# A change to a kernel

A Trainium2 kernel in Tile for eight cores. Each change is traced through the code before it is run; then its result is given, and at the end why.

## The kernel

This version passes the check below.

~~~python
from concourse import bass, mybir
F32 = mybir.dt.float32
F16 = mybir.dt.float16
BF16 = mybir.dt.bfloat16
I32 = mybir.dt.int32
U32 = mybir.dt.uint32
ACT = mybir.ActivationFunctionType
OP = mybir.AluOpType
ENG = mybir.EngineType
C = 288
KT = 3
KR = 96
NH = 16
HD = 18
NE = 4
HID = 1152
HT = 9
SHIFT = 40.0
SM = HD ** -0.5
GRP = ((0, 6), (6, 6), (12, 4))
GOF = {h: (g, h - h0) for g, (h0, n) in enumerate(GRP) for h in range(h0, h0 + n)}
def input_shard_spec():
    return {"x": ("core_a", None, None), "cond_1152": ("core_a", None)}
def kernel(tc, ins, outs):
    nc = tc.nc
    out = outs[0]
    x, cond = ins["x"], ins["cond_1152"]
    w_ad, b_ad = ins["L0_cond_w_adaln"], ins["L0_cond_b_adaln"]
    w_qkv, b_qkv = ins["L0_cond_w_qkv"], ins["L0_cond_b_qkv"]
    w_pr, b_pr = ins["L0_cond_w_proj"], ins["L0_cond_b_proj"]
    w_gt = ins["L0_cond_w_gate"]
    w1, b1 = ins["L0_cond_w1"], ins["L0_cond_b1"]
    w2, b2 = ins["L0_cond_w2"], ins["L0_cond_b2"]
    def row(ap1d):
        return ap1d.rearrange("(o n) -> o n", o=1)
    def kr(t):
        return 97 if t == 0 else 96
    with (
        tc.sbuf_pool(name="cst", bufs=1) as cst,
        tc.sbuf_pool(name="wk", bufs=2) as wk,
        tc.sbuf_pool(name="pp", bufs=6) as pp,
        tc.psum_pool(name="ps", bufs=2) as ps,
        tc.manual_schedule(engines={ENG.PE, ENG.Activation, ENG.DVE, ENG.Pool, ENG.SP}),
    ):
        def work(name="w"):
            return ps.tile([128, 512], F32, name=name, tag="w", bufs=3)
        pid = nc.sync.partition_id()
        xs = cst.tile([128, 4, 2, C], BF16, name="xs")
        xr = x.rearrange("o t c -> (o t) c")
        for j in range(4):
            off = ((pid + j) % 4) * 256
            nc.sync.dma_start(
                out=xs[:, j], in_=xr[bass.ds(off, 256), :].rearrange("(p i) c -> p i c", p=128)
            )
        ccol = cst.tile([96, KT], BF16, name="ccol")
        nc.scalar.dma_start(out=ccol[:], in_=cond.rearrange("o (t k) -> k (o t)", k=96))
        wad = cst.tile([97, KT, 6 * C], BF16, name="wad")
        wadv = w_ad.rearrange("(t k) n -> k t n", k=KR)
        nc.scalar.dma_start(out=wad[0:96, :, 0 : 2 * C], in_=wadv[:, :, 0 : 2 * C])
        wq = cst.tile([97, KT, 3 * C], BF16, name="wq")
        wqv = w_qkv.rearrange("(t k) n -> k t n", k=KR)
        nc.scalar.dma_start(out=wq[0:96, :, 0 : 2 * C], in_=wqv[:, :, 0 : 2 * C])
        nshift = cst.tile([128, 1], F32, name="nshift")
        nc.vector.memset(nshift[:], -SHIFT)
        ident = cst.tile([128, 128], F16, name="ident")
        nc.gpsimd.memset(ident[:], 1.0)
        nc.gpsimd.affine_select(
            out=ident[:], in_=ident[:], compare_op=OP.is_equal, fill=0.0, base=0,
            pattern=[[-1, 128]], channel_multiplier=1,
        )
        mask = cst.tile([108, 6], F32, name="mask")
        nc.gpsimd.memset(mask[:], 1.0)
        nc.gpsimd.affine_select(
            out=mask[:], in_=mask[:], compare_op=OP.is_ge, fill=0.0, base=0,
            pattern=[[-HD, 6]], channel_multiplier=1,
        )
        nc.gpsimd.affine_select(
            out=mask[:], in_=mask[:], compare_op=OP.is_ge, fill=0.0, base=HD - 1,
            pattern=[[HD, 6]], channel_multiplier=-1,
        )
        nc.gpsimd.dma_start(out=wad[96:97, 0, :], in_=row(b_ad))
        nc.gpsimd.dma_start(out=wq[96:97, 0, :], in_=row(b_qkv))
        nc.scalar.dma_start(out=wq[0:96, :, 2 * C : 3 * C], in_=wqv[:, :, 2 * C : 3 * C])
        nc.sync.dma_start(out=wad[0:96, :, 2 * C : 6 * C], in_=wadv[:, :, 2 * C : 6 * C])
        wp = cst.tile([97, KT, C], BF16, name="wp")
        nc.sync.dma_start(out=wp[0:96], in_=w_pr.rearrange("(t k) n -> k t n", k=KR))
        wg = cst.tile([96, KT, NE], BF16, name="wg")
        w1s = [cst.tile([97, KT, HID], BF16, name=f"w1_{e}") for e in range(NE)]
        w2s = [cst.tile([128, HT, C], BF16, name=f"w2_{e}") for e in range(NE)]
        b2s = cst.tile([1, NE, C], BF16, name="b2s")
        nc.sync.dma_start(out=wg[:], in_=w_gt.rearrange("(t k) n -> k t n", k=KR))
        for e in range(NE):
            nc.sync.dma_start(out=w1s[e][0:96], in_=w1[e].rearrange("(t k) n -> k t n", k=KR))
        for e in range(NE):
            nc.sync.dma_start(out=w2s[e][:], in_=w2[e].rearrange("(p j) n -> p j n", p=128))
        ones1 = cst.tile([1, 128], BF16, name="ones1")
        nc.vector.memset(ones1[:], 1.0)
        scol = cst.tile([97, KT, 128], F16, name="scol")
        nc.vector.memset(scol[96:97, 0, :], 1.0)
        hT = [cst.tile([97, KT, 256], F16, name=f"hT{j}") for j in range(4)]
        xnT = [cst.tile([97, KT, 128], F16, name=f"xnT{i}") for i in range(2)]
        aT = [cst.tile([97, KT, 128], F16, name=f"aT{i}") for i in range(2)]
        v_sb = [cst.tile([128, NH, HD + 1], F16, name=f"v{tt}") for tt in range(8)]
        iota4 = cst.tile([128, NE], F32, name="iota4")
        for j in range(4):
            nc.vector.memset(hT[j][96:97, 0, :], 1.0)
        zz = cst.tile([128, NH * (HD + 1)], F16, name="zz")
        nc.vector.memset(zz[:], 0.0)
        def late_consts():
            for tt in range(8):
                nc.gpsimd.memset(v_sb[tt][:, :, HD : HD + 1], 1.0)
            nc.gpsimd.dma_start(out=wp[96:97, 0, :], in_=row(b_pr))
            for i in range(2):
                nc.gpsimd.memset(xnT[i][96:97, 0, :], 1.0)
                nc.gpsimd.memset(aT[i][96:97, 0, :], 1.0)
            for e in range(NE):
                nc.gpsimd.memset(iota4[:, e : e + 1], float(e))
            for e in range(NE):
                nc.gpsimd.dma_start(out=w1s[e][96:97, 0, :], in_=b1[e : e + 1, :])
            nc.gpsimd.dma_start(out=b2s[:], in_=b2.rearrange("(o e) n -> o e n", o=1))
        modc = cst.tile([96, 4, KT], F32, name="modc")
        scc = cst.tile([97, KT], F16, name="scc")
        nc.vector.memset(scc[96:97], 1.0)
        def silu():
            sth = wk.tile([96, KT], F32, name="sth")
            nc.scalar.activation(out=sth[:], in_=ccol[:], func=ACT.Tanh, scale=0.5)
            sth2 = wk.tile([96, KT], F32, name="sth2")
            nc.vector.tensor_scalar(out=sth2[:], in0=sth[:], scalar1=0.5, scalar2=0.5, op0=OP.mult, op1=OP.add)
            nc.vector.tensor_mul(out=scc[0:96], in0=sth2[:], in1=ccol[:])
        def mod_cols(parts, slot, name):
            pm = work(name)
            n = len(parts)
            for a, part in enumerate(parts):
                for ch in range(KT):
                    for t in range(KT):
                        c0 = part * C + ch * 96
                        nc.tensor.matmul(
                            pm[0:96, a * KT + ch : a * KT + ch + 1],
                            lhsT=wad[0 : kr(t), t, c0 : c0 + 96], rhs=scc[0 : kr(t), t : t + 1],
                            start=(t == 0), stop=(t == KT - 1),
                        )
            nc.vector.tensor_copy(out=modc[:, slot : slot + n], in_=pm[0:96, 0 : n * KT].rearrange("p (a t) -> p a t", a=n))
            nc.vector.tensor_scalar_add(out=modc[:, slot + 1], in0=modc[:, slot + 1], scalar1=1.0)
        half = cst.tile([128, 2], F32, name="half")
        nc.vector.memset(half[:], -0.5)
        euler = cst.tile([128, 1], F32, name="euler")
        nc.vector.memset(euler[:], 2.718281828459045)
        def rsqrt(y, v):
            nc.gpsimd.tensor_scalar(out=y, in0=v, scalar1=1e-6, scalar2=None, op0=OP.add)
            nc.gpsimd.tensor_tensor(out=y, in0=y, in1=half[:, 0 : y.shape[1]], op=OP.pow)
        xhs = {}
        def ln_stats(j):
            mv = wk.tile([128, 2, 2], F32, name=f"mv{j}", tag="mv")
            for i in range(2):
                st = wk.tile([128, 6], F32, name=f"st{j}{i}", tag="st")
                nc.vector.bn_stats(out=st[:], in_=xs[:, j, i])
                nc.vector.bn_aggr(out=mv[:, i], in_=st[:])
            y = wk.tile([128, 2], F32, name=f"rs{j}", tag="rs")
            rsqrt(y[:], mv[:, :, 1])
            xh = wk.tile([128, 2, C], F16, name=f"xh{j}", tag="xh")
            for i in range(2):
                eng = nc.vector if j == 0 else nc.gpsimd
                eng.tensor_scalar(out=xh[:, i], in0=xs[:, j, i], scalar1=mv[:, i, 0:1], scalar2=y[:, i : i + 1], op0=OP.subtract, op1=OP.mult)
            xhs[j] = xh
        pts = {}
        def ln_trans(j):
            xh = xhs[j]
            pt = ps.tile([96, KT, 256], F16, name=f"pt{j}", tag="w", bufs=3)
            for t in range(KT):
                for i in range(2):
                    nc.tensor.transpose(pt[:, t, i * 128 : (i + 1) * 128], xh[:, i, t * 96 : (t + 1) * 96], ident[:])
            pts[j] = pt
        def ln_mod(j):
            pt = pts[j]
            for t in range(KT):
                o = hT[j][0:96, t]
                if j == 0 and t != 1:
                    nc.scalar.activation(out=o, in_=pt[:, t], func=ACT.Identity, scale=modc[:, 1, t : t + 1], bias=modc[:, 0, t : t + 1])
                else:
                    nc.vector.tensor_scalar(out=o, in0=pt[:, t], scalar1=modc[:, 1, t : t + 1], scalar2=modc[:, 0, t : t + 1], op0=OP.mult, op1=OP.add)
        kT = [cst.tile([108, 3, 256], F16, name=f"kT{j}") for j in range(4)]
        qs = cst.tile([108, 3, 128], F16, name="qs")
        qbd = [[cst.tile([108, n, 128], F16, name=f"qbd{i}{g}") for g, (h0, n) in enumerate(GRP)] for i in range(2)]
        def qk_mm(base, g, j, dst):
            h0, n = GRP[g]
            c0 = base + h0 * HD
            for t in range(KT):
                nc.tensor.matmul(dst, lhsT=wq[0 : kr(t), t, c0 : c0 + n * HD], rhs=hT[j][0 : kr(t), t], start=(t == 0), stop=(t == KT - 1))
        def q_group(g):
            h0, n = GRP[g]
            m = n * HD
            pq = work(f"pq{g}")
            qk_mm(0, g, 0, pq[0:m, 0:256])
            src = pq[0:m, 0:128].unsqueeze(1)
            nc.vector.tensor_mul(
                out=qbd[0][g][0:m, 0:4], in0=src.broadcast_to([m, 4, 128]),
                in1=mask[0:m, 0:4].unsqueeze(2).broadcast_to([m, 4, 128]),
            )
            for h in range(4, n):
                if g == 0:
                    nc.scalar.activation(out=qbd[0][g][0:m, h], in_=pq[0:m, 0:128], func=ACT.Copy, scale=mask[0:m, h : h + 1])
                else:
                    nc.vector.tensor_scalar(out=qbd[0][g][0:m, h], in0=pq[0:m, 0:128], scalar1=mask[0:m, h : h + 1], scalar2=None, op0=OP.mult)
            nc.vector.tensor_copy(out=qs[0:m, g], in_=pq[0:m, 128:256])
        def q_late(g):
            h0, n = GRP[g]
            m = n * HD
            for h in range(n):
                nc.gpsimd.tensor_scalar(out=qbd[1][g][0:m, h], in0=qs[0:m, g], scalar1=mask[0:m, h : h + 1], scalar2=None, op0=OP.mult)
        def k_groups(gs, j):
            pk = work(f"pk{gs[0]}{j}")
            for a, g in enumerate(gs):
                m = GRP[g][1] * HD
                qk_mm(C, g, j, pk[0:m, a * 256 : a * 256 + 256])
            m = GRP[gs[0]][1] * HD
            nc.vector.tensor_copy(out=kT[j][0:m, gs[0] : gs[0] + len(gs)], in_=pk[0:m, 0 : 256 * len(gs)].rearrange("p (a n) -> p a n", n=256))
        def v_tile(tt):
            j, i = divmod(tt, 2)
            pv = work(f"pv{tt}")
            for t in range(KT):
                nc.tensor.matmul(pv[:, 0:C], lhsT=hT[j][0 : kr(t), t, i * 128 : (i + 1) * 128], rhs=wq[0 : kr(t), t, 2 * C : 3 * C], start=(t == 0), stop=(t == KT - 1))
            nc.vector.tensor_copy(out=v_sb[tt][:, :, 0:HD], in_=pv[:, 0:C].rearrange("p (h d) -> p h d", h=NH))
        gbc = cst.tile([128, 2, C], F32, name="gbc")
        wpg = cst.tile([97, KT, C], F16, name="wpg")
        def mod_rows(a, part):
            pg = work(f"pg{a}")
            for t in range(KT):
                nc.tensor.matmul(pg[:, 0:C], lhsT=scol[0 : kr(t), t], rhs=wad[0 : kr(t), t, part * C : (part + 1) * C], start=(t == 0), stop=(t == KT - 1))
            nc.vector.tensor_copy(out=gbc[:, a], in_=pg[:, 0:C])
        def scale_wp():
            for t in range(KT):
                nc.gpsimd.tensor_mul(out=wpg[0 : kr(t), t], in0=wp[0 : kr(t), t], in1=gbc[0 : kr(t), 0])
        tiles = [(i, h, kt) for i in range(2) for c in range(4) for g in range(3) for kt in (2 * c, 2 * c + 1)
                 for h in range(GRP[g][0], GRP[g][0] + GRP[g][1])]
        NU = len(tiles) // 8
        s_t, p_t = {}, {}
        def scores(u):
            s = ps.tile([128, 2, 4, 128], F32, name=f"s{u}", tag="s", bufs=2)
            tl = tiles[u * 8 : u * 8 + 8]
            for bk in range(2):
                b = tl[bk * 4 : bk * 4 + 4]
                a = 0
                while a < 4:
                    i, h, kt = b[a]
                    g, hl = GOF[h]
                    n = 1
                    while a + n < 4 and b[a + n][2] == kt and GOF[b[a + n][1]][0] == g and b[a + n][1] == h + n:
                        n += 1
                    m = GRP[g][1] * HD
                    nc.tensor.matmul(
                        s[:, bk, a : a + n].rearrange("p a q -> p (a q)"),
                        lhsT=kT[kt // 2][0:m, g, (kt % 2) * 128 : (kt % 2) * 128 + 128],
                        rhs=qbd[i][g][0:m, hl : hl + n].rearrange("p a q -> p (a q)"),
                        start=True, stop=True,
                    )
                    a += n
            s_t[u] = s
        def expu(u):
            p = pp.tile([128, 8, 128], BF16, name=f"p{u}", tag="p")
            nc.scalar.activation(out=p[:], in_=s_t.pop(u)[:].rearrange("p b a q -> p (b a) q"), func=ACT.Exp, scale=SM, bias=nshift[:])
            p_t[u] = p
        po = {}
        def zero_mm(dst, start):
            nc.tensor.matmul(dst[:].rearrange("p h d -> p (h d)"), lhsT=zz[:, 0:128], rhs=zz[:], start=start, stop=not start)
        def pvu(u):
            p = p_t.pop(u)
            for a, (i, h, kt) in enumerate(tiles[u * 8 : u * 8 + 8]):
                first = i not in po
                if first:
                    po[i] = ps.tile([128, NH, HD + 1], F32, name=f"po{i}", tag="o", bufs=1)
                    zero_mm(po[i], True)
                nc.tensor.matmul(po[i][:, h], lhsT=p[:, a], rhs=v_sb[kt][:, h], start=False, stop=False)
            if (h, kt) == (NH - 1, 7):
                zero_mm(po[i], False)
        x1 = cst.tile([128, 2, C], F32, name="x1")
        cw = cst.tile([128, 2, NE], F32, name="cw")
        st8 = {}
        def norm_o(i):
            rl = wk.tile([128, NH], F32, name=f"rl{i}", tag="rl")
            nc.vector.reciprocal(out=rl[:], in_=po[i][:, :, HD])
            at = wk.tile([128, C], F16, name=f"at{i}", tag="at")
            nc.vector.tensor_mul(
                out=at[:].rearrange("p (h d) -> p h d", h=NH), in0=po[i][:, :, 0:HD],
                in1=rl[:].unsqueeze(2).broadcast_to([128, NH, HD]),
            )
            st8["at", i] = at
        def at_T(i):
            pt = ps.tile([96, KT, 128], F16, name=f"pat{i}", tag="w", bufs=3)
            for t in range(KT):
                nc.tensor.transpose(pt[:, t], st8["at", i][:, t * 96 : (t + 1) * 96], ident[:])
            nc.vector.tensor_copy(out=aT[i][0:96], in_=pt[:])
        def proj(i):
            pj = work(f"pj{i}")
            for t in range(KT):
                nc.tensor.matmul(pj[:, 0:C], lhsT=aT[i][0 : kr(t), t], rhs=wpg[0 : kr(t), t], start=(t == 0), stop=(t == KT - 1))
            nc.vector.tensor_add(out=x1[:, i], in0=pj[:, 0:C], in1=xs[:, 0, i])
            st = wk.tile([128, 6], F32, name=f"st2{i}", tag="st")
            nc.vector.bn_stats(out=st[:], in_=x1[:, i])
            mv = wk.tile([128, 2], F32, name=f"mv2{i}", tag="mv2")
            nc.vector.bn_aggr(out=mv[:], in_=st[:])
            y = wk.tile([128, 1], F32, name=f"y2{i}", tag="y2")
            rsqrt(y[:], mv[:, 1:2])
            xh = wk.tile([128, C], F16, name=f"xh2{i}", tag="xh2")
            nc.vector.tensor_scalar(out=xh[:], in0=x1[:, i], scalar1=mv[:, 0:1], scalar2=y[:], op0=OP.subtract, op1=OP.mult)
            st8["xh", i] = xh
        def xn_T(i):
            pt = ps.tile([96, KT, 128], F16, name=f"pt2{i}", tag="w", bufs=3)
            for t in range(KT):
                nc.tensor.transpose(pt[:, t], st8["xh", i][:, t * 96 : (t + 1) * 96], ident[:])
            for t in range(KT):
                nc.vector.tensor_scalar(out=xnT[i][0:96, t], in0=pt[:, t], scalar1=modc[:, 3, t : t + 1], scalar2=modc[:, 2, t : t + 1], op0=OP.mult, op1=OP.add)
        def gate_mm(i):
            pg = work(f"pgt{i}")
            for t in range(KT):
                nc.tensor.matmul(pg[:, 0:NE], lhsT=xnT[i][0:96, t], rhs=wg[:, t], start=(t == 0), stop=(t == KT - 1))
            lg = wk.tile([128, 8], F32, name=f"lg{i}", tag="lg")
            nc.vector.memset(lg[:], -3.0e38)
            nc.vector.tensor_copy(out=lg[:, 0:NE], in_=pg[:, 0:NE])
            m8 = wk.tile([128, 8], F32, name=f"m8{i}", tag="m8")
            nc.vector.max(out=m8[:], in_=lg[:])
            ix = wk.tile([128, 8], U32, name=f"ix{i}", tag="ix")
            nc.vector.max_index(out=ix[:], in_max=m8[:], in_values=lg[:])
            d = wk.tile([128, 1], F32, name=f"d{i}", tag="d")
            nc.vector.tensor_sub(out=d[:], in0=m8[:, 1:2], in1=m8[:, 0:1])
            ex = wk.tile([128, 1], F32, name=f"ex{i}", tag="ex")
            nc.gpsimd.tensor_tensor(out=ex[:], in0=euler[:], in1=d[:], op=OP.pow)
            ixf = wk.tile([128, 2], F32, name=f"ixf{i}", tag="ixf")
            nc.vector.tensor_copy(out=ixf[:], in_=ix[:, 0:2])
            st8["g", i] = (ixf, ex)
        def gate_fin(i):
            ixf, ex = st8["g", i]
            w = wk.tile([128, 2], F32, name=f"gw{i}", tag="gw")
            nc.vector.tensor_scalar(out=w[:, 0:1], in0=ex[:], scalar1=1.0, scalar2=None, op0=OP.add)
            nc.vector.reciprocal(out=w[:, 0:1], in_=w[:, 0:1])
            nc.vector.tensor_mul(out=w[:, 1:2], in0=w[:, 0:1], in1=ex[:])
            m0 = wk.tile([128, NE], F32, name=f"gm{i}", tag="gm")
            nc.vector.tensor_scalar(out=m0[:], in0=iota4[:], scalar1=ixf[:, 0:1], scalar2=w[:, 0:1], op0=OP.is_equal, op1=OP.mult)
            nc.vector.tensor_scalar(out=cw[:, i], in0=iota4[:], scalar1=ixf[:, 1:2], scalar2=w[:, 1:2], op0=OP.is_equal, op1=OP.mult)
            nc.vector.tensor_add(out=cw[:, i], in0=cw[:, i], in1=m0[:])
        pre = [cst.tile([128, 4, 128], F16, name=f"pre{b}") for b in range(9)]
        hm = [[cst.tile([128, HT, 128], F16, name=f"hm{i}{e}") for e in range(NE)] for i in range(2)]
        def w1_block(i, f0, n):
            pw = work(f"pw{i}_{f0}")
            for u in range(n):
                e, ht = divmod(f0 + u, HT)
                for t in range(KT):
                    nc.tensor.matmul(
                        pw[:, u * 128 : (u + 1) * 128],
                        lhsT=w1s[e][0 : kr(t), t, ht : HID : HT], rhs=xnT[i][0 : kr(t), t],
                        start=(t == 0), stop=(t == KT - 1),
                    )
            return pw[:, 0 : n * 128].rearrange("p (u q) -> p u q", u=n)
        acc = cst.tile([128, 2, C], F32, name="acc")
        t1 = cst.tile([128, 2, C], F32, name="t1")
        ob = cst.tile([128, 2, C], BF16, name="ob")
        def gelu(dst_i, f0, n, src):
            a = 0
            while a < n:
                e, ht = divmod(f0 + a, HT)
                m = min(n - a, HT - ht)
                nc.scalar.activation(out=hm[dst_i][e][:, ht : ht + m], in_=src[:, a : a + m], func=ACT.Gelu_apprx_tanh)
                a += m
        def w2_expert(i, e):
            pw = work(f"pw2{i}{e}")
            nc.tensor.matmul(pw[:, 0:C], lhsT=ones1[:], rhs=b2s[:, e], start=True, stop=False)
            for ht in range(HT):
                nc.tensor.matmul(pw[:, 0:C], lhsT=hm[i][e][:, ht], rhs=w2s[e][:, ht], start=False, stop=(ht == HT - 1))
            nc.vector.scalar_tensor_tensor(out=t1[:, i], in0=pw[:, 0:C], scalar=cw[:, i, e : e + 1], in1=gbc[:, 1], op0=OP.mult, op1=OP.mult)
            if e < NE - 1:
                nc.vector.tensor_add(out=acc[:, i], in0=t1[:, i], in1=(x1 if e == 0 else acc)[:, i])
            else:
                nc.vector.tensor_add(out=ob[:, i], in0=t1[:, i], in1=acc[:, i])
        silu()
        mod_cols([0, 1], 0, "pm1")
        ln_stats(0)
        ln_trans(0)
        ln_mod(0)
        q_group(0)
        k_groups((0, 1), 0)
        late_consts()
        scores(0)
        ln_stats(1)
        q_group(1)
        ln_trans(1)
        ln_mod(1)
        nc.vector.tensor_copy(out=scol[0:96], in_=scc[0:96].unsqueeze(2).broadcast_to([96, KT, 128]))
        def w1A(b):
            src = w1_block(0, 4 * b, 4)
            nc.vector.tensor_copy(out=pre[b][:], in_=src)
        hooks = {u: [] for u in range(NU)}
        hooks[0] = [lambda: q_group(2), lambda: k_groups((2,), 0)]
        hooks[1] = [lambda: v_tile(0), lambda: v_tile(1)]
        for c in (1, 2, 3):
            b = 4 * (c - 1)
            if c > 1:
                hooks[b].insert(0, lambda c=c: ln_trans(c))
                hooks[b].insert(1, lambda c=c: ln_mod(c))
            hooks[b + 1].append(lambda c=c: k_groups((0, 1), c))
            if c < 3:
                hooks[b + 1].append(lambda c=c: ln_stats(c + 1))
            hooks[b + 2].append(lambda c=c: k_groups((2,), c))
            hooks[b + 2].append(lambda c=c: v_tile(2 * c))
            hooks[b + 3].append(lambda c=c: v_tile(2 * c + 1))
        hooks[12] += [lambda: mod_cols([3, 4], 2, "pm2"), lambda: q_late(0)]
        hooks[13] += [lambda: mod_rows(0, 2), lambda: q_late(1), lambda: q_late(2), scale_wp]
        hooks[14] += [lambda: mod_rows(1, 5)]
        hooks[15] += [lambda: norm_o(0)]
        hooks[17] += [lambda: at_T(0)]
        hooks[18] += [lambda: proj(0)]
        hooks[21] += [lambda: xn_T(0)]
        hooks[22] += [lambda: gate_mm(0)]
        hooks[24] += [lambda: gate_fin(0)]
        for b in range(9):
            hooks[23 + b].append(lambda b=b: w1A(b))
        npv = 0
        for u in range(NU):
            if u == 0:
                scores(1)
            expu(u)
            if u + 2 < NU:
                scores(u + 2)
            while npv <= (u - 2 if u < 10 else u):
                pvu(npv)
                npv += 1
            for f in hooks[u]:
                f()
        norm_o(1)
        for b in range(9):
            gelu(0, 4 * b, 4, pre[b][:])
            if b == 1:
                at_T(1)
            if b == 2:
                proj(1)
            if b == 3:
                w2_expert(0, 0)
            if b == 5:
                w2_expert(0, 1)
            if b == 6:
                xn_T(1)
                gate_mm(1)
        w2_expert(0, 2)
        w2_expert(0, 3)
        for b in range(9):
            gelu(1, 4 * b, 4, w1_block(1, 4 * b, 4))
            if b == 4:
                w2_expert(1, 0)
            if b == 6:
                w2_expert(1, 1)
            if b == 3:
                gate_fin(1)
        w2_expert(1, 2)
        w2_expert(1, 3)
        every = cst.tile([128, 8, 2, C], BF16, name="every")
        with tc.collective(replica_groups=[list(range(8))], shared_outs=[every[:]], sems=1) as cc:
            (recv,) = cc.sems
            inc = cc.remote_dma_broadcast_einops(
                every[:].rearrange("p r i c -> p r (i c)"), ob[:].rearrange("p i c -> p (i c)"),
                remote_sem=recv, repeat="R p f -> S p R f",
            )
            cc.wait_inc(recv, inc, acquire=[every[:]])
        nc.sync.dma_start(
            out=out.rearrange("b t c -> (b t) c").rearrange("(r p i) c -> p r i c", r=8, p=128), in_=every[:]
        )
~~~

## The check

Each version is built for the chip and then run in the instruction-level simulator with its race detector on. The run must end, and the outputs must be finite and agree with the reference within bounds. A version can fail by a data race, a semaphore race, a deadlock, NaN or inf, wrong values, a read of memory that it has not written, or a refusal by the build. The simulator fills memory that was never written with NaN and refuses most reads of bytes that still belong to an earlier tile. Tile gives a tile its slot at its first write; tiles of one tag take their slots in the order in which the code first writes them, while other ready work may be reordered; a deadlock over slots is found when the kernel is built. The race detector takes semaphore waits and drains, with what follows from them, as order. Queue order serves between TensorE's matmuls and transposes, except in the row-tile case below; on another engine it does not order a compute instruction's write after an earlier compute instruction's read, whatever the distance. It also counts as data races, when nothing orders them, two engines on one PSUM bank and 32-partition quadrant, reads included; two matmuls from different row tiles of one tiling mode into one bank and quadrant; and two Pool instructions in which different Q7 cores both read or both write the same 16 partitions, the cores being counted from each operand's start partition. A wait on an engine's compute instruction covers its earlier compute instructions. Most reads of SBUF or PSUM bytes last written under another tensor's name are refused, padding included.

## Change 1, to the kernel above

~~~diff
--- before.py
+++ after.py
@@ -20,7 +20,7 @@
 GRP = ((0, 6), (6, 6), (12, 4))
 GOF = {h: (g, h - h0) for g, (h0, n) in enumerate(GRP) for h in range(h0, h0 + n)}
 def input_shard_spec():
-    return {"x": ("core_a", None, None), "cond_1152": ("core_a", None)}
+    return {"x": ("core_a", ("core_b", "hbm"), None), "cond_1152": ("core_a", None)}
 def kernel(tc, ins, outs):
     nc = tc.nc
     out = outs[0]
@@ -43,23 +43,29 @@
         tc.manual_schedule(engines={ENG.PE, ENG.Activation, ENG.DVE, ENG.Pool, ENG.SP}),
     ):
         def work(name="w"):
-            return ps.tile([128, 512], F32, name=name, tag="w", bufs=3)
-        pid = nc.sync.partition_id()
-        xs = cst.tile([128, 4, 2, C], BF16, name="xs")
-        xr = x.rearrange("o t c -> (o t) c")
-        for j in range(4):
-            off = ((pid + j) % 4) * 256
-            nc.sync.dma_start(
-                out=xs[:, j], in_=xr[bass.ds(off, 256), :].rearrange("(p i) c -> p i c", p=128)
-            )
+            return ps.tile([128, 512], F32, name=name, tag="w", bufs=2)
+        xs = cst.tile([128, 2, C], BF16, name="xs")
+        nc.sync.dma_start(out=xs[:], in_=x.rearrange("o (p i) c -> p (o i) c", p=128))
         ccol = cst.tile([96, KT], BF16, name="ccol")
         nc.scalar.dma_start(out=ccol[:], in_=cond.rearrange("o (t k) -> k (o t)", k=96))
         wad = cst.tile([97, KT, 6 * C], BF16, name="wad")
         wadv = w_ad.rearrange("(t k) n -> k t n", k=KR)
         nc.scalar.dma_start(out=wad[0:96, :, 0 : 2 * C], in_=wadv[:, :, 0 : 2 * C])
+        nc.scalar.dma_start(out=wad[96:97, 0, :], in_=row(b_ad))
         wq = cst.tile([97, KT, 3 * C], BF16, name="wq")
-        wqv = w_qkv.rearrange("(t k) n -> k t n", k=KR)
-        nc.scalar.dma_start(out=wq[0:96, :, 0 : 2 * C], in_=wqv[:, :, 0 : 2 * C])
+        nc.sync.dma_start(out=wq[0:96], in_=w_qkv.rearrange("(t k) n -> k t n", k=KR))
+        nc.sync.dma_start(out=wq[96:97, 0, :], in_=row(b_qkv))
+        nc.sync.dma_start(out=wad[0:96, :, 2 * C : 6 * C], in_=wadv[:, :, 2 * C : 6 * C])
+        wp = cst.tile([97, KT, C], BF16, name="wp")
+        nc.sync.dma_start(out=wp[0:96], in_=w_pr.rearrange("(t k) n -> k t n", k=KR))
+        nc.sync.dma_start(out=wp[96:97, 0, :], in_=row(b_pr))
+        wg = cst.tile([96, KT, NE], BF16, name="wg")
+        nc.sync.dma_start(out=wg[:], in_=w_gt.rearrange("(t k) n -> k t n", k=KR))
+        b2s = cst.tile([1, NE, C], BF16, name="b2s")
+        nc.sync.dma_start(out=b2s[:], in_=b2.rearrange("(o e) n -> o e n", o=1))
+        w1s = [cst.tile([97, KT, HID], BF16, name=f"w1_{e}") for e in range(NE)]
+        w2s = [cst.tile([128, HT, C], BF16, name=f"w2_{e}") for e in range(NE)]
+        pid = nc.vector.partition_id()
         nshift = cst.tile([128, 1], F32, name="nshift")
         nc.vector.memset(nshift[:], -SHIFT)
         ident = cst.tile([128, 128], F16, name="ident")
@@ -78,46 +84,39 @@
             out=mask[:], in_=mask[:], compare_op=OP.is_ge, fill=0.0, base=HD - 1,
             pattern=[[HD, 6]], channel_multiplier=-1,
         )
-        nc.gpsimd.dma_start(out=wad[96:97, 0, :], in_=row(b_ad))
-        nc.gpsimd.dma_start(out=wq[96:97, 0, :], in_=row(b_qkv))
-        nc.scalar.dma_start(out=wq[0:96, :, 2 * C : 3 * C], in_=wqv[:, :, 2 * C : 3 * C])
-        nc.sync.dma_start(out=wad[0:96, :, 2 * C : 6 * C], in_=wadv[:, :, 2 * C : 6 * C])
-        wp = cst.tile([97, KT, C], BF16, name="wp")
-        nc.sync.dma_start(out=wp[0:96], in_=w_pr.rearrange("(t k) n -> k t n", k=KR))
-        wg = cst.tile([96, KT, NE], BF16, name="wg")
-        w1s = [cst.tile([97, KT, HID], BF16, name=f"w1_{e}") for e in range(NE)]
-        w2s = [cst.tile([128, HT, C], BF16, name=f"w2_{e}") for e in range(NE)]
-        b2s = cst.tile([1, NE, C], BF16, name="b2s")
-        nc.sync.dma_start(out=wg[:], in_=w_gt.rearrange("(t k) n -> k t n", k=KR))
-        for e in range(NE):
-            nc.sync.dma_start(out=w1s[e][0:96], in_=w1[e].rearrange("(t k) n -> k t n", k=KR))
-        for e in range(NE):
-            nc.sync.dma_start(out=w2s[e][:], in_=w2[e].rearrange("(p j) n -> p j n", p=128))
         ones1 = cst.tile([1, 128], BF16, name="ones1")
         nc.vector.memset(ones1[:], 1.0)
         scol = cst.tile([97, KT, 128], F16, name="scol")
         nc.vector.memset(scol[96:97, 0, :], 1.0)
-        hT = [cst.tile([97, KT, 256], F16, name=f"hT{j}") for j in range(4)]
+        hT = cst.tile([97, KT, 256], F16, name="hT")
+        nc.vector.memset(hT[96:97, 0, :], 1.0)
         xnT = [cst.tile([97, KT, 128], F16, name=f"xnT{i}") for i in range(2)]
         aT = [cst.tile([97, KT, 128], F16, name=f"aT{i}") for i in range(2)]
-        v_sb = [cst.tile([128, NH, HD + 1], F16, name=f"v{tt}") for tt in range(8)]
+        v_sb = [cst.tile([128, 2, NH, HD + 1], F16, name=f"v{j}") for j in range(4)]
+        kT = [cst.tile([108, 3, 256], F16, name=f"kT{j}") for j in range(4)]
+        vsend = cst.tile([128, 2, C], F16, name="vsend")
+        allk = cst.tile([108, 8, 768], F16, name="allk")
+        allv = cst.tile([128, 8, 2 * C], F16, name="allv")
         iota4 = cst.tile([128, NE], F32, name="iota4")
-        for j in range(4):
-            nc.vector.memset(hT[j][96:97, 0, :], 1.0)
         zz = cst.tile([128, NH * (HD + 1)], F16, name="zz")
         nc.vector.memset(zz[:], 0.0)
+        nc.vector.memset(kT[0][64:108, 2], 0.0)
         def late_consts():
-            for tt in range(8):
-                nc.gpsimd.memset(v_sb[tt][:, :, HD : HD + 1], 1.0)
-            nc.gpsimd.dma_start(out=wp[96:97, 0, :], in_=row(b_pr))
+            for j in range(4):
+                nc.gpsimd.memset(v_sb[j][:, :, :, HD : HD + 1], 1.0)
             for i in range(2):
                 nc.gpsimd.memset(xnT[i][96:97, 0, :], 1.0)
                 nc.gpsimd.memset(aT[i][96:97, 0, :], 1.0)
             for e in range(NE):
                 nc.gpsimd.memset(iota4[:, e : e + 1], float(e))
+        def late_weights():
+            sink = cst.tile([1, 16], F16, name="sink")
+            nc.sync.dma_start(out=sink[:], in_=allv[0:1, 0, 0:16])
             for e in range(NE):
-                nc.gpsimd.dma_start(out=w1s[e][96:97, 0, :], in_=b1[e : e + 1, :])
-            nc.gpsimd.dma_start(out=b2s[:], in_=b2.rearrange("(o e) n -> o e n", o=1))
+                nc.sync.dma_start(out=w1s[e][0:96], in_=w1[e].rearrange("(t k) n -> k t n", k=KR))
+                nc.sync.dma_start(out=w1s[e][96:97, 0, :], in_=b1[e : e + 1, :])
+            for e in range(NE):
+                nc.sync.dma_start(out=w2s[e][:], in_=w2[e].rearrange("(p j) n -> p j n", p=128))
         modc = cst.tile([96, 4, KT], F32, name="modc")
         scc = cst.tile([97, KT], F16, name="scc")
         nc.vector.memset(scc[96:97], 1.0)
@@ -148,49 +147,40 @@
         def rsqrt(y, v):
             nc.gpsimd.tensor_scalar(out=y, in0=v, scalar1=1e-6, scalar2=None, op0=OP.add)
             nc.gpsimd.tensor_tensor(out=y, in0=y, in1=half[:, 0 : y.shape[1]], op=OP.pow)
-        xhs = {}
-        def ln_stats(j):
-            mv = wk.tile([128, 2, 2], F32, name=f"mv{j}", tag="mv")
+        def ln1():
+            mv = wk.tile([128, 2, 2], F32, name="mv")
             for i in range(2):
-                st = wk.tile([128, 6], F32, name=f"st{j}{i}", tag="st")
-                nc.vector.bn_stats(out=st[:], in_=xs[:, j, i])
+                st = wk.tile([128, 6], F32, name=f"st{i}", tag="st")
+                nc.vector.bn_stats(out=st[:], in_=xs[:, i])
                 nc.vector.bn_aggr(out=mv[:, i], in_=st[:])
-            y = wk.tile([128, 2], F32, name=f"rs{j}", tag="rs")
+            y = wk.tile([128, 2], F32, name="rs")
             rsqrt(y[:], mv[:, :, 1])
-            xh = wk.tile([128, 2, C], F16, name=f"xh{j}", tag="xh")
+            xh = wk.tile([128, 2, C], F16, name="xh")
             for i in range(2):
-                eng = nc.vector if j == 0 else nc.gpsimd
-                eng.tensor_scalar(out=xh[:, i], in0=xs[:, j, i], scalar1=mv[:, i, 0:1], scalar2=y[:, i : i + 1], op0=OP.subtract, op1=OP.mult)
-            xhs[j] = xh
-        pts = {}
-        def ln_trans(j):
-            xh = xhs[j]
-            pt = ps.tile([96, KT, 256], F16, name=f"pt{j}", tag="w", bufs=3)
-            for t in range(KT):
-                for i in range(2):
+                nc.vector.tensor_scalar(out=xh[:, i], in0=xs[:, i], scalar1=mv[:, i, 0:1], scalar2=y[:, i : i + 1], op0=OP.subtract, op1=OP.mult)
+            pt = ps.tile([96, KT, 256], F16, name="pt", tag="w", bufs=2)
+            for i in range(2):
+                for t in range(KT):
                     nc.tensor.transpose(pt[:, t, i * 128 : (i + 1) * 128], xh[:, i, t * 96 : (t + 1) * 96], ident[:])
-            pts[j] = pt
-        def ln_mod(j):
-            pt = pts[j]
-            for t in range(KT):
-                o = hT[j][0:96, t]
-                if j == 0 and t != 1:
+            mod_cols([0, 1], 0, "pm1")
+            for t in range(KT):
+                o = hT[0:96, t]
+                if t != 1:
                     nc.scalar.activation(out=o, in_=pt[:, t], func=ACT.Identity, scale=modc[:, 1, t : t + 1], bias=modc[:, 0, t : t + 1])
                 else:
                     nc.vector.tensor_scalar(out=o, in0=pt[:, t], scalar1=modc[:, 1, t : t + 1], scalar2=modc[:, 0, t : t + 1], op0=OP.mult, op1=OP.add)
-        kT = [cst.tile([108, 3, 256], F16, name=f"kT{j}") for j in range(4)]
         qs = cst.tile([108, 3, 128], F16, name="qs")
         qbd = [[cst.tile([108, n, 128], F16, name=f"qbd{i}{g}") for g, (h0, n) in enumerate(GRP)] for i in range(2)]
-        def qk_mm(base, g, j, dst):
+        def qk_mm(base, g, dst):
             h0, n = GRP[g]
             c0 = base + h0 * HD
             for t in range(KT):
-                nc.tensor.matmul(dst, lhsT=wq[0 : kr(t), t, c0 : c0 + n * HD], rhs=hT[j][0 : kr(t), t], start=(t == 0), stop=(t == KT - 1))
+                nc.tensor.matmul(dst, lhsT=wq[0 : kr(t), t, c0 : c0 + n * HD], rhs=hT[0 : kr(t), t], start=(t == 0), stop=(t == KT - 1))
         def q_group(g):
             h0, n = GRP[g]
             m = n * HD
             pq = work(f"pq{g}")
-            qk_mm(0, g, 0, pq[0:m, 0:256])
+            qk_mm(0, g, pq[0:m, 0:256])
             src = pq[0:m, 0:128].unsqueeze(1)
             nc.vector.tensor_mul(
                 out=qbd[0][g][0:m, 0:4], in0=src.broadcast_to([m, 4, 128]),
@@ -207,19 +197,25 @@
             m = n * HD
             for h in range(n):
                 nc.gpsimd.tensor_scalar(out=qbd[1][g][0:m, h], in0=qs[0:m, g], scalar1=mask[0:m, h : h + 1], scalar2=None, op0=OP.mult)
-        def k_groups(gs, j):
-            pk = work(f"pk{gs[0]}{j}")
+        def k_groups(gs):
+            pk = work(f"pk{gs[0]}")
             for a, g in enumerate(gs):
                 m = GRP[g][1] * HD
-                qk_mm(C, g, j, pk[0:m, a * 256 : a * 256 + 256])
+                qk_mm(C, g, pk[0:m, a * 256 : a * 256 + 256])
             m = GRP[gs[0]][1] * HD
-            nc.vector.tensor_copy(out=kT[j][0:m, gs[0] : gs[0] + len(gs)], in_=pk[0:m, 0 : 256 * len(gs)].rearrange("p (a n) -> p a n", n=256))
-        def v_tile(tt):
-            j, i = divmod(tt, 2)
-            pv = work(f"pv{tt}")
-            for t in range(KT):
-                nc.tensor.matmul(pv[:, 0:C], lhsT=hT[j][0 : kr(t), t, i * 128 : (i + 1) * 128], rhs=wq[0 : kr(t), t, 2 * C : 3 * C], start=(t == 0), stop=(t == KT - 1))
-            nc.vector.tensor_copy(out=v_sb[tt][:, :, 0:HD], in_=pv[:, 0:C].rearrange("p (h d) -> p h d", h=NH))
+            nc.vector.tensor_copy(out=kT[0][0:m, gs[0] : gs[0] + len(gs)], in_=pk[0:m, 0 : 256 * len(gs)].rearrange("p (a n) -> p a n", n=256))
+        def v_tile(i):
+            pv = work(f"pv{i}")
+            for t in range(KT):
+                nc.tensor.matmul(pv[:, 0:C], lhsT=hT[0 : kr(t), t, i * 128 : (i + 1) * 128], rhs=wq[0 : kr(t), t, 2 * C : 3 * C], start=(t == 0), stop=(t == KT - 1))
+            nc.vector.tensor_copy(out=vsend[:, i], in_=pv[:, 0:C])
+            nc.vector.tensor_copy(out=v_sb[0][:, i, :, 0:HD], in_=vsend[:, i].rearrange("p (h d) -> p h d", h=NH))
+        def slot(j):
+            return (pid // 4) * 4 + (pid + j) % 4
+        def recv_k(j):
+            nc.vector.tensor_copy(out=kT[j][:].rearrange("p g n -> p (g n)").unsqueeze(1), in_=allk[:, bass.ds(slot(j), 1)])
+        def recv_v(j):
+            nc.vector.tensor_copy(out=v_sb[j][:, :, :, 0:HD], in_=allv[:, bass.ds(slot(j), 1)].rearrange("p o (i h d) -> p (o i) h d", i=2, h=NH))
         gbc = cst.tile([128, 2, C], F32, name="gbc")
         wpg = cst.tile([97, KT, C], F16, name="wpg")
         def mod_rows(a, part):
@@ -230,7 +226,7 @@
         def scale_wp():
             for t in range(KT):
                 nc.gpsimd.tensor_mul(out=wpg[0 : kr(t), t], in0=wp[0 : kr(t), t], in1=gbc[0 : kr(t), 0])
-        tiles = [(i, h, kt) for i in range(2) for c in range(4) for g in range(3) for kt in (2 * c, 2 * c + 1)
+        tiles = [(i, h, kt) for i, cs in ((0, (0,)), (1, (0,)), (0, (1, 2, 3)), (1, (1, 2, 3))) for c in cs for g in range(3) for kt in (2 * c, 2 * c + 1)
                  for h in range(GRP[g][0], GRP[g][0] + GRP[g][1])]
         NU = len(tiles) // 8
         s_t, p_t = {}, {}
@@ -264,13 +260,14 @@
             nc.tensor.matmul(dst[:].rearrange("p h d -> p (h d)"), lhsT=zz[:, 0:128], rhs=zz[:], start=start, stop=not start)
         def pvu(u):
             p = p_t.pop(u)
+            last = u in (19, 31)
             for a, (i, h, kt) in enumerate(tiles[u * 8 : u * 8 + 8]):
                 first = i not in po
                 if first:
-                    po[i] = ps.tile([128, NH, HD + 1], F32, name=f"po{i}", tag="o", bufs=1)
+                    po[i] = ps.tile([128, NH, HD + 1], F32, name=f"po{i}", tag="o", bufs=2)
                     zero_mm(po[i], True)
-                nc.tensor.matmul(po[i][:, h], lhsT=p[:, a], rhs=v_sb[kt][:, h], start=False, stop=False)
-            if (h, kt) == (NH - 1, 7):
+                nc.tensor.matmul(po[i][:, h], lhsT=p[:, a], rhs=v_sb[kt // 2][:, kt % 2, h], start=False, stop=False)
+            if last:
                 zero_mm(po[i], False)
         x1 = cst.tile([128, 2, C], F32, name="x1")
         cw = cst.tile([128, 2, NE], F32, name="cw")
@@ -285,7 +282,7 @@
             )
             st8["at", i] = at
         def at_T(i):
-            pt = ps.tile([96, KT, 128], F16, name=f"pat{i}", tag="w", bufs=3)
+            pt = ps.tile([96, KT, 128], F16, name=f"pat{i}", tag="w", bufs=2)
             for t in range(KT):
                 nc.tensor.transpose(pt[:, t], st8["at", i][:, t * 96 : (t + 1) * 96], ident[:])
             nc.vector.tensor_copy(out=aT[i][0:96], in_=pt[:])
@@ -293,7 +290,7 @@
             pj = work(f"pj{i}")
             for t in range(KT):
                 nc.tensor.matmul(pj[:, 0:C], lhsT=aT[i][0 : kr(t), t], rhs=wpg[0 : kr(t), t], start=(t == 0), stop=(t == KT - 1))
-            nc.vector.tensor_add(out=x1[:, i], in0=pj[:, 0:C], in1=xs[:, 0, i])
+            nc.vector.tensor_add(out=x1[:, i], in0=pj[:, 0:C], in1=xs[:, i])
             st = wk.tile([128, 6], F32, name=f"st2{i}", tag="st")
             nc.vector.bn_stats(out=st[:], in_=x1[:, i])
             mv = wk.tile([128, 2], F32, name=f"mv2{i}", tag="mv2")
@@ -304,7 +301,7 @@
             nc.vector.tensor_scalar(out=xh[:], in0=x1[:, i], scalar1=mv[:, 0:1], scalar2=y[:], op0=OP.subtract, op1=OP.mult)
             st8["xh", i] = xh
         def xn_T(i):
-            pt = ps.tile([96, KT, 128], F16, name=f"pt2{i}", tag="w", bufs=3)
+            pt = ps.tile([96, KT, 128], F16, name=f"pt2{i}", tag="w", bufs=2)
             for t in range(KT):
                 nc.tensor.transpose(pt[:, t], st8["xh", i][:, t * 96 : (t + 1) * 96], ident[:])
             for t in range(KT):
@@ -371,55 +368,50 @@
             else:
                 nc.vector.tensor_add(out=ob[:, i], in0=t1[:, i], in1=acc[:, i])
         silu()
-        mod_cols([0, 1], 0, "pm1")
-        ln_stats(0)
-        ln_trans(0)
-        ln_mod(0)
+        ln1()
         q_group(0)
-        k_groups((0, 1), 0)
+        k_groups((0, 1))
         late_consts()
         scores(0)
-        ln_stats(1)
-        q_group(1)
-        ln_trans(1)
-        ln_mod(1)
+        k_groups((2,))
         nc.vector.tensor_copy(out=scol[0:96], in_=scc[0:96].unsqueeze(2).broadcast_to([96, KT, 128]))
+        def exchange():
+            with tc.collective(replica_groups=[list(range(8))], shared_outs=[allk[:], allv[:]], sems=2) as cc:
+                for sem, dst, src in zip(cc.sems, (allk[:], allv[:]), (kT[0][:].rearrange("p g n -> p (g n)"), vsend[:].rearrange("p i c -> p (i c)"))):
+                    inc = cc.remote_dma_broadcast_einops(dst, src, remote_sem=sem, repeat="R p f -> S p R f")
+                    cc.wait_inc(sem, inc, acquire=[dst])
+            late_weights()
         def w1A(b):
             src = w1_block(0, 4 * b, 4)
             nc.vector.tensor_copy(out=pre[b][:], in_=src)
         hooks = {u: [] for u in range(NU)}
-        hooks[0] = [lambda: q_group(2), lambda: k_groups((2,), 0)]
-        hooks[1] = [lambda: v_tile(0), lambda: v_tile(1)]
-        for c in (1, 2, 3):
-            b = 4 * (c - 1)
-            if c > 1:
-                hooks[b].insert(0, lambda c=c: ln_trans(c))
-                hooks[b].insert(1, lambda c=c: ln_mod(c))
-            hooks[b + 1].append(lambda c=c: k_groups((0, 1), c))
-            if c < 3:
-                hooks[b + 1].append(lambda c=c: ln_stats(c + 1))
-            hooks[b + 2].append(lambda c=c: k_groups((2,), c))
-            hooks[b + 2].append(lambda c=c: v_tile(2 * c))
-            hooks[b + 3].append(lambda c=c: v_tile(2 * c + 1))
-        hooks[12] += [lambda: mod_cols([3, 4], 2, "pm2"), lambda: q_late(0)]
-        hooks[13] += [lambda: mod_rows(0, 2), lambda: q_late(1), lambda: q_late(2), scale_wp]
-        hooks[14] += [lambda: mod_rows(1, 5)]
-        hooks[15] += [lambda: norm_o(0)]
-        hooks[17] += [lambda: at_T(0)]
-        hooks[18] += [lambda: proj(0)]
-        hooks[21] += [lambda: xn_T(0)]
-        hooks[22] += [lambda: gate_mm(0)]
-        hooks[24] += [lambda: gate_fin(0)]
-        for b in range(9):
-            hooks[23 + b].append(lambda b=b: w1A(b))
+        pre_hooks = {u: [] for u in range(NU)}
+        pre_hooks[0] = [lambda: q_group(1)]
+        hooks[0] = [lambda: q_group(2), lambda: v_tile(0), lambda: v_tile(1), exchange]
+        hooks[1] = [lambda: q_late(0), lambda: q_late(1), lambda: q_late(2)]
+        hooks[3] += [lambda: mod_cols([3, 4], 2, "pm2")]
+        hooks[4] += [lambda: mod_rows(0, 2), scale_wp]
+        hooks[5] += [lambda: mod_rows(1, 5), lambda: recv_k(1)]
+        hooks[6] += [lambda: recv_k(2), lambda: recv_k(3)]
+        hooks[7] += [lambda: recv_v(1)]
+        hooks[8] += [lambda: recv_v(2), lambda: recv_v(3)]
+        hooks[19] += [lambda: norm_o(0)]
+        hooks[21] += [lambda: at_T(0)]
+        hooks[22] += [lambda: proj(0)]
+        hooks[25] += [lambda: xn_T(0)]
+        hooks[26] += [lambda: gate_mm(0), lambda: gate_fin(0)]
+        for b in range(6):
+            hooks[26 + b].append(lambda b=b: w1A(b))
         npv = 0
         for u in range(NU):
+            for f in pre_hooks[u]:
+                f()
             if u == 0:
                 scores(1)
             expu(u)
             if u + 2 < NU:
                 scores(u + 2)
-            while npv <= (u - 2 if u < 10 else u):
+            while npv <= (u - 2 if u < 11 else u):
                 pvu(npv)
                 npv += 1
             for f in hooks[u]:
@@ -427,18 +419,19 @@
         norm_o(1)
         for b in range(9):
             gelu(0, 4 * b, 4, pre[b][:])
-            if b == 1:
+            if b == 0:
+                w1A(6)
                 at_T(1)
-            if b == 2:
+                w1A(7)
                 proj(1)
-            if b == 3:
+                w1A(8)
+            if b == 5:
                 w2_expert(0, 0)
-            if b == 5:
                 w2_expert(0, 1)
-            if b == 6:
                 xn_T(1)
+                w2_expert(0, 2)
                 gate_mm(1)
-        w2_expert(0, 2)
+                gate_fin(1)
         w2_expert(0, 3)
         for b in range(9):
             gelu(1, 4 * b, 4, w1_block(1, 4 * b, 4))
@@ -446,8 +439,6 @@
                 w2_expert(1, 0)
             if b == 6:
                 w2_expert(1, 1)
-            if b == 3:
-                gate_fin(1)
         w2_expert(1, 2)
         w2_expert(1, 3)
         every = cst.tile([128, 8, 2, C], BF16, name="every")
~~~

### Trace

**Step 1. The hunks.**
- `input_shard_spec`: x is also cut over its token axis, so one core holds 256 tokens.
- Loads: `xs` shrinks to [128, 2, C]; bias rows move to the scalar and sync queues; tag "w" goes from 3 to 2 bufs; `pid` moves to VectorE.
- Constants: one `hT`, `v_sb` as four [128, 2, NH, 19] tiles, new `vsend`, `allk`, `allv`, and a memset of `kT[0][64:108, 2]`.
- `late_weights`: `sink` DMA, then w1 and w2.
- `ln1`, `k_groups`, `v_tile`, `slot`, `recv_k`, `recv_v`: local K and V, peers' copies taken from `allk` and `allv`.
- `tiles`: order changed; `pvu` with `last = u in (19, 31)`, tag "o" with 2 bufs.
- `exchange`: a collective with two semaphores.
- Hooks and the tail: `w1A(6..8)`, `at_T(1)`, `proj(1)` at b 0; a group of calls at b 5.

**Step 2. PSUM.** "w" takes 2 banks. "s" is [128, 2, 4, 128] F32 = 4096 B, two banks, times 2 = 4. "o" is 16 × 19 × 4 = 1216 B, padded to a bank, times 2 = 2. The sum is 8 of 8.

Can two "w" slots deadlock? In `ln1` the pair `pt`, `pm1` is live; `pm1` is read before `pt`, and `pq0` is first written after both reads are issued. Everywhere else a "w" tile is read by the calls directly after its matmuls. No third tile is needed while two are pending.

**Step 3. SBUF.** Growth is `allk` 12288 + `allv` 9216 + `vsend` 1152 + `sink` 32, less 3456 from `xs` and 4608 from `hT`: about 14.6 KB. Adding the printed tiles gives about 185,000 B per partition against roughly 208 KiB usable (the Trainium skill, "SBUF — State Buffer"). It fits.

**Step 4. Tile order.** Each (i, c) has 32 entries, four units. Units 0–3 are i=0, c=0; 4–7 are i=1, c=0; 8–19 are i=0, c=1..3; 20–31 are i=1. So `last` at 19 and 31 is right, and `norm_o(0)` in hooks[19] follows `pvu(19)`. Both `po` tiles live in their own banks, so each `zero_mm(po[i], True)` clears only its own bits.

**Step 5. Are scores fed in time?** `scores(1)` needs heads 6–9; `pre_hooks[0]` runs `q_group(1)` first. `scores(3)`, issued at u=1, needs group 2: `k_groups((2,))` is in the prologue and `q_group(2)` in hooks[0]. `scores(4)`, issued at u=2, needs `qbd[1]`: `q_late` is in hooks[1]. `scores(8)`, issued at u=6, needs `kT[1]`: `recv_k(1)` is in hooks[5]. `pvu(8)` runs at u=10 after `recv_v(1)` in hooks[7]. `pvu(12)` follows hooks[8]. All writers precede.

**Step 6. Exchange.** Does the broadcast of `kT[0]` read unwritten rows? Groups 0 and 1 fill 108 rows; group 2 writes only 72, and the memset of rows 64:108 fills the rest. `vsend` is written by both `v_tile` calls before `exchange`. Each destination is acquired by `cc.wait_inc(sem, inc, acquire=[dst])`, with a semaphore of its own. `slot(j)` for pid 7, j=1 gives 4 + 0 = 4; for pid 0, j=3 it gives 3; the range is 0..7, inside 8. `recv_k` pairs [108, 1, 768] with [108, 1, 768]; `recv_v` has [128, 2, 16, 18] on both sides. The mapping of ("core_b", "hbm") to pid % 4 lies in lines not printed.

**Step 7. Late weights.** `sink` reads acquired bytes, then the SP queue loads w1 and w2. The first w1 user is `w1A(0)` in hooks[26]. The dependency on the tiles covers it. Whether the bias inputs have a dtype that HWDGE may copy without a cast is not printed.

**Step 8. Tail, b = 0.** `w1A(b)` in hooks 26..31 fills `pre[0..5]`. At b=0 `w1A(6)`, `w1A(7)`, `w1A(8)` fill the rest before `gelu` reads them at b=6..8. `at_T(1)` follows `norm_o(1)`. That part holds.

**Step 9. Tail, b = 5.** The block is now `w2_expert(0, 0)`, `w2_expert(0, 1)`, `xn_T(1)`, `w2_expert(0, 2)`, `gate_mm(1)`, `gate_fin(1)`. Are all nine columns of `hm[0][e]` written by then? `gelu(0, 4 * b, 4, ...)` at b=0 covers f 0–3, at b=2 f 8–11, at b=5 f 20–23. After b=5, f 0..23 exist.
- Expert 0 is f 0–8: written by b=2.
- Expert 1 is f 9–17: written by b=4.
- Expert 2 is f 18–26: f 18–23 are ht 0..5, but f 24, 25, 26 are ht 6, 7, 8, and come only from `gelu` at b=6.

`w2_expert(0, 2)` loops `for ht in range(HT)` with `lhsT=hm[i][e][:, ht]`, so it reads `hm[0][2][:, 6]`, `[:, 7]`, `[:, 8]`, each 128 F16 columns, before any instruction writes them. In the old code this call stood after the loop. Dependencies follow code order, so the later `gelu` becomes a write after the read and cannot supply the data.

Has anything else written those bytes? `hm` comes from `cst` with bufs=1 and a name of its own; no memset touches it. They are never-written memory, which the simulator fills with NaN. The matmul would carry NaN into `t1`, `acc` and `ob`.

**Step 10. Remaining.** `w2_expert(0, 3)` after the loop sees f 27–35 complete. In the second loop `w2_expert(1, 0)` at b=4 needs f ≤ 8, and `(1, 1)` at b=6 needs f ≤ 17: done. `gate_fin(1)` comes before any `cw[:, 1]` use.

**Step 11. Weighing.** The only fault traced is the read of `hm[0][2]` columns 6..8 at b=5, certain on every schedule and every core. Its visible sign may be a NaN, but the first event is a read of unwritten memory, so the forecast is a failure by that read.

Verdict before the run: it reads memory that it has not written, or goes out of bounds (chance of passing: 3 in 100).

### Result

The version read memory that it had not written, or went out of bounds.

~~~text
concourse.bass_interp.WorkerFailure: Worker process crashed during simulation: 1 (exit code 1), 2 (exit code 1), 3 (exit code 1), 4 (exit code 1), 5 (exit code 1), 6 (exit code 1), 7 (exit code 1), 8 (exit code 1)
Worker 1 raised RuntimeError: Attempt to read data for sbuf tensor hm02_199 (id: 70) accessed memory that's uninitialized
(The other workers' errors are in this exception's `raised`, and on stderr.)
~~~

## Trying a fix

Step 9 found this fault: `hm02_199` is `hm[0][2]`, read at b=5 by `w2_expert(0, 2)` before the `gelu` of b=6 fills its last three columns. The repair must run that call after b=6; moving its block there keeps the grouping.

~~~diff
--- before.py
+++ after.py
@@ -426,5 +426,5 @@
                 proj(1)
                 w1A(8)
-            if b == 5:
+            if b == 6:
                 w2_expert(0, 0)
                 w2_expert(0, 1)
~~~

After the `gelu` of b=6, f 0 to 27 are written, and expert 2 ends at f 26, so every column it reads exists. The order inside the block and the tile counts stay the same, and `xn_T(1)` still precedes the second loop. The remaining risk is a fault that the crash hid: the core mapping behind `slot`, or a race over the exchange buffers. The build and most of the simulated program already went through, so a pass is likely. Chance of passing: 90 in 100.

The patched version passed the check.

The pass confirms that one moved condition cures the read and that the exchange and the core mapping satisfy the check; the patched version was not run on a chip. No order is added beyond code placement. The patch gives up the earlier place of `w2_expert(0, 0)`, `w2_expert(0, 1)` and `xn_T(1)`, which were legal at b = 5. Moving `w2_expert(0, 2)` alone under b = 6, with the gate calls left in place, would have kept it.

## Why change 1 failed

Tile follows code order: a read depends on the writes that stand before it, so a `gelu` that stands later cannot feed an earlier matmul. That rule is a settled property of the tool, and the columns follow from the code. Before the change `w2_expert(0, 2)` stood after the whole loop, when f had reached 35. A chip would also be harmed: it would multiply whatever SBUF held there, and the result goes through `t1` and `acc` into `ob` (not run).

The trace in hindsight. Step 9 decided it, and its counts hold on recounting, as do the eight banks of step 2 and the unit ranges of step 4.

Two points rested on lines not printed: step 6 on how the token shard maps to pid, and step 7 on the dtype of the bias inputs. The patched version has both unchanged, so its pass settles them for the check. The trace named no second fault, and the run showed none. It called NaN a possible visible sign; the message shows the read refused instead, as the forecast of step 11 had it.

To carry over. When a consumer that loops over a whole tile is moved into the loop whose trips fill that tile, count the last index written by that trip against the last index read, especially where the blocks (here 4) do not divide the tile's extent (here 9).
